# A change to a kernel

A Trainium2 kernel in raw Bass. Each change is traced through the code before it is run; then its result is given, and at the end why.

## The inputs

From the reference program:

~~~python
kernel_name = 'mk_xattn_ffn_d1_seqx_r2_4f4bd9'
~~~

The reference program's inputs, by name, type and shape:

~~~text
x: float32 [8, 512, 2048]
ctx_4096: float32 [8, 512, 2048]
L0_ffn_A_w: float32 [512, 2048]
L0_ffn_B_w: float32 [2048, 512]
L0_ffn_Wq_w: float32 [16, 2048]
L0_ffn_keys: float32 [64, 16]
~~~

## The kernel

This version passes the check below. Parts that the changes do not touch are left out, as marked.

~~~python
from contextlib import ExitStack
import numpy as np
import concourse.bass as bass
from concourse import mybir
F32 = mybir.dt.float32
F32R = mybir.dt.float32r
ALU = mybir.AluOpType
ACT = mybir.ActivationFunctionType
B, L, D = 8, 512, 2048
P = 128
CH = 512
GPB = D // CH
# ... lines 13 to 18 left out
NFFN, EXPERTS, RANK, RDIM, TOPE = 512, 64, 8, 16, 16
SCALING = 2.0
TOKENS = B * L
TT = TOKENS // P
KD = D // P
KN = NFFN // P
# ... lines 25 to 105 left out
def build_program(nc, x, ctx, a_w, b_w, wq_w, keys, tables, out):
    with ExitStack() as st:
# ... lines 108 to 115 left out
        def sem(name):
            return st.enter_context(nc.semaphore(name))
# ... lines 118 to 149 left out
        rows = [sb(f"rows{n}", [P, D]) for n in range(2)]
        xin, cin = sb("xin", [P, D // 2]), sb("cin", [P, D // 2])
        a_in = under("a_in", [P, KD, NFFN])
        a_lo, a_hi = sb("a_lo", [P, KD, NFFN], F32R), sb("a_hi", [P, KD, NFFN], F32R)
        rows += [sb(f"rows{n}", [P, D]) for n in range(2, RING)]
        xn, xt = sb("xn", [P, D]), sb("xt", [P, 2, KD, P], F32R)
        xt_full = xn[:].rearrange("p (q m n) -> p q m n", q=4, n=P)
        wq, keys4, q_sb = sb("wq", [P, KD, 32]), sb("keys4", [P, EXPERTS]), sb("q_sb", [P, P])
        best, best_neg, best_exp = sb("best", [P, TOPE]), sb("best_neg", [P, 1]), sb("best_exp", [P, TOPE])
        gate_sum, gate_inv = sb("gate_sum", [P, 1]), sb("gate_inv", [P, 1])
        scores, rest = sb("scores", [P, EXPERTS]), sb("rest", [P, EXPERTS])
        score_exp, gate = sb("score_exp", [P, EXPERTS]), sb("gate", [P, EXPERTS])
        zg = sb("zg", [P, NFFN])
        zt_hi, zt_lo = sb("zt_hi", [P, KN, P], F32R), sb("zt_lo", [P, KN, P], F32R)
        b_in = under("b_in", [P, 4, KN, 512])
        b_lo, b_hi = sb("b_lo", [P, 4, KN, 512], F32R), sb("b_hi", [P, 4, KN, 512], F32R)
        tp_ps = [ps(f"tp{n}", [P, 4, P]) for n in range(2)]
        z_ps, sc_ps, zt_ps = ps("z", [P, NFFN]), ps("score_sums", [P, 512]), ps("zt", [P, KN, P])
        out_ps = [ps(f"out{n}", [P, 512]) for n in range(2)]
        tp_ps.append(ps("tp2", [P, 4, P]))
        tp_ps.append(zt_ps)
        start_loaded = [sem(f"start_loaded{n}") for n in range(GPB)]
        tables_loaded, fwd_loaded, x0_half = sem("tables_loaded"), sem("fwd_loaded"), sem("x0_half")
        stat_loaded, stat_used = sem("stat_loaded"), sem("stat_used")
        stat_summed, near_done, norm_part = sem("stat_summed"), sem("near_done"), sem("norm_part")
        count_set, quarter_meant, quarter_used = sem("count_set"), sem("quarter_meant"), sem("quarter_used")
        norm_step, root_done, norm_ready = sem("norm_step"), sem("root_done"), sem("norm_ready")
        consts_set, off_summed, off_squared = sem("consts_set"), sem("off_summed"), sem("off_squared")
        x_loaded = [sem(f"x_loaded{n}") for n in range(2)]
        v_loaded, last_loaded, normed = sem("v_loaded"), sem("last_loaded"), sem("normed")
        v1_loaded = sem("v1_loaded")
        x_half, x_ready, v_half, v_ready = sem("x_half"), sem("x_ready"), sem("v_half"), sem("v_ready")
        evac_ready, evac_act, evac_dve, minus_done = sem("evac_ready"), sem("evac_act"), sem("evac_dve"), sem("minus_done")
        dc_scaled, dc_ready, dc_put = sem("dc_scaled"), sem("dc_ready"), sem("dc_put")
        w_copied, cyc_folded, edges_done = sem("w_copied"), sem("cyc_folded"), sem("edges_done")
        last_copied, z_part = sem("last_copied"), sem("z_part")
        half_set, norm2_step = sem("half_set"), sem("norm2_step")
        cin2_loaded, xin2_loaded = sem("cin2_loaded"), sem("xin2_loaded")
        pair_ready, prod_ready, add_done = sem("pair_ready"), sem("prod_ready"), sem("add_done")
        lag_ready, cos_copied, lag_folded, low_copied, corr_summed = (
            sem("lag_ready"), sem("cos_copied"), sem("lag_folded"), sem("low_copied"), sem("corr_summed"))
        topk_step = [sem(f"topk_step{t}") for t in range(CT)]
        exp_done, inv_done, picked = sem("exp_done"), sem("inv_done"), sem("picked")
        weighted, w_folded, first_folded = sem("weighted"), sem("w_folded"), sem("first_folded")
        even_copied, att_done, stored = sem("even_copied"), sem("att_done"), sem("stored")
        rows_loaded = [[sem(f"rows_loaded{n}_{h}") for h in range(2)] for n in range(RING)]
        small_loaded, xin_loaded, out_stored = sem("small_loaded"), sem("xin_loaded"), sem("out_stored")
        cin_loaded, c_added = sem("cin_loaded"), sem("c_added")
        part_loaded = [sem(f"part_loaded{n}") for n in range(PARTS)]
        part_hi, part_lo, pool_low = sem("part_hi"), sem("part_lo"), sem("pool_low")
        x2_added, stat2_step, root2_done, norm2_ready = (
# ... lines 201 to 206 stand in the diff
        tp_hi, tp_lo, tp_full = sem("tp_hi"), sem("tp_lo"), sem("tp_full")
        q_ready, q_copied, sc_ready, sc_copied = sem("q_ready"), sem("q_copied"), sem("sc_ready"), sem("sc_copied")
        route_step, gate_exp, gate_step, gate_ready = (
            sem("route_step"), sem("gate_exp"), sem("gate_step"), sem("gate_ready"))
        z_ready, zg_ready, zt_ready, zt_hi_done, zt_lo_done = (
            sem("z_ready"), sem("zg_ready"), sem("zt_ready"), sem("zt_hi_done"), sem("zt_lo_done"))
        out_ready, out_taken = sem("out_ready"), sem("out_taken")
        x_t = x.rearrange("b (j p) d -> b p j d", p=P)
        ctx_t = ctx.rearrange("b (j p) d -> b p j d", p=P)
        att_t = out.rearrange("b (j p) d -> b p j d", p=P)
        x_halves = x.rearrange("b l d -> (b l) d").rearrange("(h p) d -> h p d", p=P // 2)
        out_quarters, out_eighths = (out.rearrange("b l d -> (b l) d").rearrange("(h p) d -> h p d", p=P // n) for n in (4, 8))
        out_halves = out.rearrange("b l d -> (b l) d").rearrange("(h p) d -> h p d", p=P // 2)
        def at_tile(arr, t, pieces=2):
            return arr[bass.ds(pieces * t, pieces)].rearrange("h p d -> (h p) d")
        def quarter(r, off):
            return (3 + r + off) % GPB, (3 + r + off) // GPB
        def at_group(arr, k, r, off):
            q, later = quarter(r, off)
            return arr[bass.ds(k + later, 1), :, :, q * CH:(q + 1) * CH].rearrange("o p j c -> (o p) j c")
        def turned(l):
            return (pair_ps[:, 2, :], evac_ps[0][:], pair_ps[:, 3, :], evac_ps[1][:])[l]
        def turned_last(l):
            return (lag_ps[0][:], evac_ps[0][:], lag_ps[1][:], evac_ps[1][:])[l]
        def left_in(t):
            return evac_ps[t][:] if t < 2 else lag_ps[t - 2][:]
        def is_step(i, n):
            return isinstance(i, int) and i == n
        def evac_cyc(i, n):
            return n if is_step(i, 0) else 12 * i - 4 + n
        def evac_neg(i, n):
            return 4 + n if is_step(i, 0) else 12 * i + n
        def evac_wt(i, n):
            return 12 * i + 4 + n - (8 if is_step(i, GROUPS) else 0)
        def pair_x(i, n):
            return n if is_step(i, 0) else 8 * i - 6 + n
        def pair_w(i, n):
            return 8 * i - 4 + n - (2 if is_step(i, GROUPS) else 0)
        def pair_out(i, n):
            return 8 * i + n - (2 if is_step(i, GROUPS) else 0)
        def prod_x(i, n):
            return n if is_step(i, 0) else 6 * i - 4 + n
        def prod_w(i, n):
            return 6 * i - 2 + n - (2 if is_step(i, GROUPS) else 0)
        def corr_at(i, t, second):
            return 8 * i + 4 * (t // 2) + 2 * second + t % 2 + 1
        def topk_at(i, stage):
            return 6 * i + stage + 1
        def exp_at(i, t, small):
            return 8 * i + 4 * (t // 2) + 2 * small + t % 2 + 1
        W_BLOCKS = (2, 3, 0, 1)
        W_FOLDS = 12
        W_ORDER = (1, 0, 2, 3)
        LAST_ORDER = (1, 0, 3, 2)
        W_EDGES = 3
        CYC_FOLDS = 4
        def folded_of(g, t):
            return first_folded if g == GROUPS - 1 and t < 2 else w_folded
        NORM_OPS = LT
        NORM_PARTS = 1 + 2 * LT
        NORM_STEPS = LT + 1
        def steps(body):
            for i in range(GROUPS + 1):
                k, r = (i - 3) // GPB, (i - 3) % GPB
                body(k, r, i < GROUPS, i >= 1, i + 1 < GROUPS, k + 2 < B)
        def part_of(n, a, b):
            if n < 4:
                return a[:, 4 * n:4 * n + 4, :].rearrange("p m c -> p (m c)")
            return b[:, n - 4, :, :].rearrange("p m c -> p (m c)")
        HALVES = (slice(0, D // 2), slice(D // 2, D))
        cin2, xin2 = (p_f[:, 2 * n:2 * n + 2, :].rearrange("p t c -> p (t c)") for n in range(2))
        def partner(j):
            return j - j % RING + (j % RING ^ 1)
        def tile_count(k, j):
            return 16 * (k + j // RING + 1)
        def tp_at(t, q):
            return 4 * t + q
        def bank_of(t, q):
            return q % 2 if is_step(t, 0) else q
        def out_at(t, q):
            return 4 * t + q
        def z_bank(u):
            return out_ps[1] if is_step(u, 1) else z_ps
        def out_bank_of(u, q):
            return z_ps if is_step(u, 1) and q == 1 else out_ps[q % 2]
        def turned_z(u, low):
            return xt[:, low, 0:KN, :] if is_step(u, TT) else (zt_lo if low else zt_hi)[:]
        FIRST_SPREAD = 4
# ... lines 295 to 300 stand in the diff
            return later_tile(u) and spread(u + 2)
        def each_tile(eng, body):
            body(0, -1, 3, True, False, True)
            for r in range(RING):
                body(1 + r, 0, r, True, True, True)
            with eng.Fori(1, TT // RING - 1) as k:
                for r in range(RING):
                    body(RING * k + 1 + r, k, r, True, True, True)
            for r in range(RING):
                u = TT - RING + 1 + r
                body(u, TT // RING - 1, r, u < TT, True, u + 1 < TT)
        block = st.enter_context(nc.Block())
        @block.sync
        def _(sp):
            def load_x(k, r, off):
                sp.dma_start(xfs[(3 + r + off) % 2][:], at_group(x_t, k, r, off)).then_inc(x_loaded[(3 + r + off) % 2], 16)
            def load_v(k, r, off):
                sp.dma_start(vf[:], at_group(ctx_t, k, r, off)).then_inc(v_loaded, 16)
            def load_last(k, r, off):
                q, later = quarter(r, off)
                row = ctx[bass.ds(k + later, 1), LAST_ROW:LAST_ROW + 1, q * CH:(q + 1) * CH].rearrange("o p c -> (o p) c")
                sp.dma_start(v_last[:], row.broadcast_to((P, CH))).then_inc(last_loaded, 16)
            def load_stat(k, r, dst, signal):
                sp.dma_start(dst, x_t[bass.ds(k + 2, 1), :, :, r * CH:(r + 1) * CH]
                             .rearrange("o p j c -> (o p) j c")).then_inc(signal, 16)
            for q, buf in enumerate((e[:], pick[:], p_f[:], r_f[:, 4:8, :])):
                load_stat(-2, q, buf, start_loaded[q])
                if q == 1:
                    load_v(-1, 1, 0)
            sp.dma_start(fwd[:].rearrange("p n m -> p (n m)"), tables["fwd"]).then_inc(fwd_loaded, 16)
            sp.dma_start(ones[:], tables["ones"]).then_inc(fwd_loaded, 16)
            load_last(-1, 1, 0)
            load_stat(-1, 0, stat_in[:], stat_loaded)
            sp.dma_start(att_sb[:], at_group(ctx_t, -1, 1, 1)).then_inc(v1_loaded, 16)
            sp.dma_start(lags[:], tables["lags"]).then_inc(tables_loaded, 16)
            sp.dma_start(ident[:], tables["ident"]).then_inc(tables_loaded, 16)
            sp.dma_start(wts[:].rearrange("p n m -> p (n m)"), tables["wts"]).then_inc(tables_loaded, 16)
            sp.dma_start(back[:].rearrange("p n m -> p (n m)"), tables["back"]).then_inc(tables_loaded, 16)
            def body(k, r, a, b, f, s):
                i = 4 * k + 3 + r
                if is_step(i, 0):
                    sp.wait_ge(stat_used, LT * 2)
                    load_stat(-1, 1, stat_in[:], stat_loaded)
                if i + 2 < GROUPS:
                    sp.wait_ge(pair_ready, pair_x(i, 1) + 1)
# ... lines 346 to 391 left out
            def store_last(r):
                to = at_tile(out_eighths, TT - 1, 8)
                for q in range(4):
                    sp.wait_ge(out_taken, out_at(TT - 1, q) + 1)
# ... lines 396 to 402 left out
                    load_rows(0, 0, h)
                load_others(0, 0, 0)
                sp.wait_ge(v_ready, i + 1)
                for h in range(2):
                    load_rows(0, 1, h)
                sp.wait_ge(pair_ready, pair_x(i, 1) + 1)
                load_part(0)
                sp.wait_ge(evac_dve, 2 * i + 2)
                sp.wait_ge(dc_ready, i + 1)
                load_part(1)
                load_part(2)
                load_others(0, 0, 1)
                sp.wait_ge(prod_ready, prod_w(i, 3) + 1)
                sp.wait_ge(dc_put, i)
                load_part(3)
                load_others(0, 1, 0)
                sp.wait_ge(lag_ready, CT * GROUPS)
                sp.dma_start(cin2, at_tile(out_halves, partner(1))[:, HALVES[1]]).then_inc(cin2_loaded, 16)
                sp.dma_start(xin2, at_tile(x_halves, 1)[:, HALVES[1]]).then_inc(xin2_loaded, 16)
            def last_step(i):
                sp.wait_ge(evac_ready, evac_wt(i, 3) + 1)
                for h in range(2):
                    load_rows(0, 2, h)
                load_others(0, 2, 0)
                sp.wait_ge(prod_ready, prod_w(i, 1) + 1)
                for h in range(2):
                    load_rows(0, 3, h)
                sp.wait_ge(pair_ready, pair_w(i, 3) + 1)
                sp.dma_start(wq[:].rearrange("p m r -> p (m r)"), wq_w).then_inc(small_loaded, 16)
                sp.dma_start(keys4[:], keys).then_inc(small_loaded, 16)
                load_part(4)
                load_partner(0, 2, 1)
                sp.wait_ge(add_done, prod_w(i, 3) + 1)
                load_part(5)
                load_part(6)
                load_input(0, 2, 1)
                sp.wait_ge(pair_ready, pair_out(i, 1) + 1)
                load_part(7)
            steps(body)
            def store_turn(t, h):
                sp.wait_ge(xn_half, 2 * (t - FIRST_SPREAD) + h + 1)
                sp.dma_start(turn_rows[h], xn[:, h * (D // 2):(h + 1) * (D // 2)]).then_inc(turn_stored[h], 16)
            def load_turn(t, h):
                sp.wait_ge(turn_stored[h], 16 * (t - FIRST_SPREAD + 1))
                from_rows = turn_rows[h].rearrange("(c j) (b f) -> b j c f", c=4, b=4)
# ... lines 448 to 453 stand in the diff
                    load_rows(k, 3 + r, 1)
                if later_tile(u) and b:
                    load_others(k, 3 + r, 1)
                if later_tile(u + 1):
# ... lines 458 to 463 stand in the diff
                    store_half(u, r, 0)
                    if later_tile(u + 1):
                        sp.wait_ge(out_stored, 16 * (2 * u - 1))
                        load_rows(k, 4 + r, 0)
# ... lines 468 to 473 stand in the diff
                            load_turn(u + 2, h)
            each_tile(sp, tile_step)
            sp.wait_ge(out_stored, 2 * 16 * (TT + 1))
        @block.tensor
        def _(pe):
            def split_mm(out, lhs_hi, lhs_lo, rhs_hi, rhs_lo, start, stop):
                nc.tensor.matmul(out, lhs_hi, rhs_hi, start=start, stop=False)
                nc.tensor.matmul(out, lhs_hi, rhs_lo, start=False, stop=False)
                return nc.tensor.matmul(out, lhs_lo, rhs_hi, start=False, stop=stop)
            def turn_tile(t, q):
                if q == 0:
                    pe.wait_ge(xn_ready, t + 1)
                n = tp_at(t, q)
                if is_step(t, 0):
                    if q >= 2:
                        pe.wait_ge(tp_lo, n - 1)
                elif is_step(t, 1):
                    if q == 2:
                        pe.wait_ge(att_done, GROUPS)
                elif q == 3:
                    pe.wait_ge(zt_hi_done, t - 1)
                    pe.wait_ge(zt_lo_done, t - 1)
                for m in range(4):
                    last = nc.tensor.transpose(tp_ps[bank_of(t, q)][:, m, :], xn[:, (4 * q + m) * P:(4 * q + m + 1) * P], ident[:])
                last.then_inc(tp_ready, 1)
            def queries(t, q):
                if is_step(t, 0):
                    if q == 0:
                        pe.wait_ge(small_loaded, 32)
                elif q == 0:
                    pe.wait_ge(sc_copied, t)
                    pe.wait_ge(q_copied, t)
                pe.wait_ge(tp_full, tp_at(t, q) + 1)
                for j in range(4):
                    last = nc.tensor.matmul(sc_ps[32 * j:32 * j + 32, 0:P], wq[:, 4 * q + j, :], xt_full[:, q, j, :],
                                            start=q == 0, stop=q == 3)
                last.then_inc(q_ready, 1)
            pe.wait_ge(fwd_loaded, 32)
            def body(k, r, a, b, f, s):
                i = 4 * k + 3 + r
                v = att_sb if is_step(i, 1) else vf
                def ctx_cyclic():
                    pe.wait_ge(v_ready, i + 1)
                    for n, fold in enumerate((0, 3, 2, 1)):
                        if n < 2:
# ... lines 519 to 670 left out
                            second_corr()
                if is_step(i, GROUPS):
                    turn_tile(0, 0)
                    turn_tile(0, 1)
                if is_step(i, 1):
                    second_corr()
                if b:
                    pe.wait_ge(prod_ready, prod_w(i, 2) + 1)
                    pe.wait_ge(add_done, prod_w(i, 0) + 1)
                    for bank in (0, 1):
                        out_row(bank, 0)
                    pe.wait_ge(add_done, prod_w(i, 1) + 1)
                    for bank in (0, 1):
                        out_row(bank, 1)
                    pe.wait_ge(prod_ready, prod_w(i, 3) + 1)
                    for bank in (2, 3):
                        out_row(bank, 0)
                        out_row(bank, 1)
                    if is_step(i, GROUPS):
                        turn_tile(0, 2)
                        queries(0, 0)
                    pe.wait_ge(add_done, prod_w(i, 2) + 1)
                    pe.wait_ge(dc_put, i)
                    out_row(0, 2)
                    out_row(1, 2).then_inc(pair_ready, 1)
                    if is_step(i, GROUPS):
                        turn_tile(0, 3)
                        queries(0, 1)
                    pe.wait_ge(add_done, prod_w(i, 3) + 1)
                    out_row(2, 2)
                    out_row(3, 2).then_inc(pair_ready, 1)
            steps(body)
            def tile_step(u, k, r, a, b, f):
                def score_experts():
                    pe.wait_ge(q_copied, u + 1)
                    nc.tensor.matmul(sc_ps[:, P:P + EXPERTS], q_sb[:], keys4[:], start=True, stop=True).then_inc(sc_ready, 1)
                if is_step(u, 0):
                    queries(0, 2)
                    queries(0, 3)
                elif a and not is_step(u, 1):
                    if is_step(u, 2):
                        for q in range(4):
                            queries(u, q)
                    pe.wait_ge(tp_lo, tp_at(u, 3) + 1)
                def turn_z(t=u):
                    pe.wait_ge(zg_ready, t)
# ... lines 717 to 723 stand in the diff
                        pe.wait_ge(tp_hi, tp_at(u, 3) + 1)
                    if is_step(u, 2):
                        pe.wait_ge(out_taken, out_at(0, 1) + 1)
                    for kt in range(KD):
                        if (is_step(u, 0) or is_step(u, 1)) and kt % 4 == 0:
                            pe.wait_ge(tp_hi, tp_at(u, kt // 4) + 1)
                            pe.wait_ge(tp_lo, tp_at(u, kt // 4) + 1)
                        if is_step(u, 0) and kt == 8:
                            pe.wait_ge(tp_lo, tp_at(0, 3) + 1)
                            for q in range(4):
                                turn_tile(1, q)
                        if is_step(u, 1) and kt == 8:
                            for q in range(4):
                                queries(1, q)
                            pe.wait_ge(tp_lo, tp_at(1, 3) + 1)
                            turn_z()
                        if is_step(u, 0) and kt % 4 == 0:
                            pe.wait_ge(part_hi, kt // 4 + 1)
                            pe.wait_ge(part_lo, kt // 4 + 1)
                        if is_step(u, 0) and kt == 4:
                            score_experts()
                        last = split_mm(z_bank(u)[:], xt[:, 0, kt, :], xt[:, 1, kt, :], a_hi[:, kt, :], a_lo[:, kt, :],
                                        kt == 0, kt == KD - 1)
                        if is_step(u, 0) and kt in (3, 7, 11):
                            last.then_inc(z_part, 1)
                    last.then_inc(z_ready, 1)
                    if b:
                        score_experts()
                def out_bank(q):
                    if is_step(u, 1):
                        pe.wait_ge(part_hi, 4 + q + 1)
                        if q in (0, 2):
                            pe.wait_ge(pool_low, q // 2 + 1)
                        else:
                            pe.wait_ge(part_lo, 5 if q == 1 else 6)
                        if q == 3:
                            pe.wait_ge(zg_ready, 2)
                    if not (is_step(u, 1) and q != 2):
                        pe.wait_ge(out_taken, out_at(u - 1, q) - 1)
                    for m in range(KN):
                        last = split_mm(out_bank_of(u, q)[:], turned_z(u, 0)[:, m, :], turned_z(u, 1)[:, m, :],
                                        b_hi[:, q, m, :], b_lo[:, q, m, :], m == 0, m == KN - 1)
                    last.then_inc(out_ready, 1)
                if f and not (is_step(u, 0) or spread(u + 1)):
                    for q in range(4):
                        turn_tile(u + 1, q)
                if b:
# ... lines 771 to 773 left out
                    for q in range(4):
# ... lines 775 to 778 left out
                        if is_step(u, TT - 1) and q == 1:
                            turn_z(TT)
            each_tile(pe, tile_step)
        @block.vector
        def _(dve):
# ... lines 784 to 805 left out
            def first_normalizers():
# ... lines 807 to 809 left out
                nc.vector.tensor_tensor(near, near, root, ALU.mult).then_inc(norm_ready, 1)
                dve.wait_ge(norm_ready, 1)
                nc.vector.tensor_tensor(near, near, root, ALU.mult).then_inc(norm_ready, 1)
                dve.wait_ge(norm_ready, 2)
                nc.vector.scalar_tensor_tensor(rstd[:], near, 1.5, root, ALU.add, ALU.mult).then_inc(norm_ready, 1)
                dve.wait_ge(norm_ready, 3)
                nc.vector.tensor_tensor(shift[:], mv[:, :, 0], rstd[:], ALU.mult).then_inc(norm_ready, 1)
# ... lines 817 to 846 left out
            def tile_low(t, q):
                dve.wait_ge(tp_hi, tp_at(t, q) + 1)
                part = slice(4 * q, 4 * q + 4)
                nc.vector.tensor_tensor(xt[:, 1, part, :], tp_ps[bank_of(t, q)][:], xt[:, 0, part, :].bitcast(F32),
                                        ALU.subtract).then_inc(tp_lo, 1)
            def turn_spread(t, q):
                h, g = q // 2, q % 2
                if g == 0:
                    dve.wait_ge(turn_loaded[h], 64 * (t - FIRST_SPREAD + 1))
# ... lines 856 to 863 left out
            def tile_mean(t):
# ... lines 865 to 870 left out
                nc.vector.tensor_scalar(half2, mean2[:, 1:2], EPS, -0.5, ALU.add, ALU.mult).then_inc(stat2_step, 1)
                nc.vector.tensor_scalar(minus2, mean2[:, 0:1], -1.0, None, ALU.mult).then_inc(stat2_step, 1)
# ... lines 873 to 875 left out
            def body(k, r, a, b, f, s):
                i = 4 * k + 3 + r
                cur, before = (r + 1) % 2, r % 2
                def products(idx, pair, vs, cos_plus=0.0, sin_plus=0.0):
                    c_ps, s_ps = (pair_ps[:, 2 * pair + part, :].unsqueeze(1).broadcast_to((P, 2, CH)) for part in range(2))
                    slot = prod[:, pair, :, :]
                    if not (isinstance(idx, int) and idx < 2):
                        dve.wait_ge(add_done, idx - 1)
                    if cos_plus:
                        nc.vector.scalar_tensor_tensor(slot[:, 0:2, :], c_ps, cos_plus, vs[:, 0:2, :], ALU.add, ALU.mult)
                    else:
                        nc.vector.tensor_tensor(slot[:, 0:2, :], c_ps, vs[:, 0:2, :], ALU.mult)
                    if sin_plus:
                        op = nc.vector.scalar_tensor_tensor(slot[:, 2:4, :], s_ps, sin_plus, vs[:, 1:3, :], ALU.add, ALU.mult)
                    else:
                        op = nc.vector.tensor_tensor(slot[:, 2:4, :], s_ps, vs[:, 1:3, :], ALU.mult)
                    op.then_inc(prod_ready, 1)
                def evac_sin(n, i=i, cur=cur):
# ... lines 894 to 898 left out
                    nc.vector.scalar_tensor_tensor(v_neg[cur][:, 3 * n + 1, :], v_last[:], ones[:, n:n + 1], evac_ps[1][:],
                                                   ALU.mult, ALU.add).then_inc(evac_dve, 1)
# ... lines 901 to 933 left out
                def topk(t, stage):
# ... lines 935 to 937 left out
                    elif stage == 1:
                        dve.wait_ge(topk_step[t], topk_at(i, 0))
                        op = nc.vector.tensor_scalar(neg_max[:, t:t + 1], top[:, t, 0:1], -1.0, None, ALU.mult)
# ... lines 941 to 959 left out
                def pick_weights(t):
                    dve.wait_ge(topk_step[t], topk_at(i, 5))
                    nc.vector.scalar_tensor_tensor(e[:, t, :], left_in(t), NEG, e[:, t, :],
                                                   ALU.is_equal, ALU.mult).then_inc(picked, 1)
# ... lines 964 to 1101 left out
                        topk(3, 1)
                        topk(3, 2)
                        topk_stages((2, 3), (3,))
                    else:
                        topk_stages((0, 1), (0,))
                        if is_step(i, 0):
                            evac_sin(1)
                        topk_stages((0, 1), range(1, 6))
                        for t in (0, 1):
                            choose(t)
                        sums_of((2, 3))
                        topk_stages((2, 3), range(4))
                if is_step(i, GROUPS - 1):
                    choose_last()
                if b:
                    add_att()
                if s and r == 2 and k + 2 > 1:
                    later_sums(k + 2)
                if a and not is_step(i, GROUPS - 1):
                    choose_last()
                if is_step(i, GROUPS - 1):
                    half_statistics(0, 0, 0)
            steps(body)
            def tile_step(u, k, r, a, b, f):
                def route():
                    dve.wait_ge(sc_ready, u + 1)
                    nc.vector.tensor_copy(scores[:], sc_ps[:, P:P + EXPERTS]).then_inc(sc_copied, 1)
                    hold(sc_copied, u + 1)
                    nc.vector.max(best[:, 0:8], scores[:]).then_inc(route_step, 1)
                    dve.wait_ge(route_step, 5 * u + 1)
                    nc.vector.tensor_scalar(best_neg[:], best[:, 0:1], -1.0, None, ALU.mult).then_inc(route_step, 1)
                    nc.vector.match_replace(rest[:], best[:, 0:8], scores[:], NEG).then_inc(route_step, 1)
                    hold(route_step, 5 * u + 3)
                    nc.vector.max(best[:, 8:16], rest[:]).then_inc(route_step, 1)
                    hold(route_step, 5 * u + 4)
                    nc.vector.match_replace(rest[:], best[:, 8:16], rest[:], NEG).then_inc(route_step, 1)
                def gate_z():
                    dve.wait_ge(gate_exp, 2 * u + 2)
                    nc.vector.reciprocal(gate_inv[:], gate_sum[:]).then_inc(gate_step, 1)
                    dve.wait_ge(gate_step, 2 * u + 1)
                    dve.wait_ge(route_step, 5 * u + 5)
                    nc.vector.tensor_scalar(gate[:], rest[:], NEG, gate_inv[:], ALU.is_equal, ALU.mult).then_inc(gate_step, 1)
                    dve.wait_ge(gate_step, 2 * u + 2)
                    nc.vector.tensor_tensor(gate[:], gate[:], score_exp[:], ALU.mult).then_inc(gate_ready, 1)
                    dve.wait_ge(gate_ready, u + 1)
# ... lines 1147 to 1155 stand in the diff
                    nc.vector.scalar_tensor_tensor(rows[r][:, cols], out_bank_of(u, q)[:], SCALING, rows[r][:, cols],
                                                   ALU.mult, ALU.add).then_inc(out_taken, 1)
                def zt_low(t=u):
                    dve.wait_ge(zt_hi_done, t)
                    nc.vector.tensor_tensor(turned_z(t, 1), zt_ps[:], turned_z(t, 0).bitcast(F32), ALU.subtract).then_inc(zt_lo_done, 1)
                if is_step(u, 0):
                    route()
                    tile_low(1, 0)
                    half_statistics(2, 2, 0)
                    tile_low(1, 1)
                    half_statistics(2, 2, 1)
                    tile_low(1, 2)
                    tile_mean(2)
                    gate_z()
                    tile_low(1, 3)
                    invert_root(2)
                    return
                if is_step(u, 1):
                    zt_low()
                    part_low(5)
                    route()
                    part_low(7)
                    add_out(0)
                    tile_low(2, 0)
                    tile_low(2, 1)
                    gate_z()
                    add_out(1)
                    tile_low(2, 2)
                    tile_low(2, 3)
                    half_statistics(3, 3, 0)
                    add_out(2)
                    half_statistics(3, 3, 1)
                    tile_mean(3)
# ... lines 1189 to 1194 stand in the diff
                    for q in range(4):
                        turn_spread(u + 1, q)
                if later_tile(u):
                    half_statistics(u + 2, (r + 3) % RING, 0)
                if a:
                    route()
                if f:
                    tile_low(u + 1, 0)
                add_out(0)
                if f:
                    tile_low(u + 1, 1)
                if later_tile(u):
                    half_statistics(u + 2, (r + 3) % RING, 1)
                    tile_mean(u + 2)
                if a:
                    gate_z()
                add_out(1)
                if f:
                    tile_low(u + 1, 2)
                    tile_low(u + 1, 3)
                if is_step(u, TT - 1):
                    zt_low(TT)
                add_out(2)
                if later_tile(u):
                    invert_root(u + 2)
                add_out(3)
            each_tile(dve, tile_step)
        @block.scalar
        def _(act):
            def norm(k, r, off, tiles, src=None):
                for j in tiles:
                    t = slice(j, j + 1)
                    part = xfs[(3 + r + off) % 2][:, j, :]
                    nc.scalar.activation(part, part if src is None else src[:, j, :], ACT.Identity, bias=shift[:, t], scale=rstd[:, t]).then_inc(normed, 1)
            def norm_inputs(k, r, off):
                g = 4 * k + 3 + r + off
                act.wait_ge(x_loaded[g % 2], 16 * (g // 2))
                act.wait_ge(norm_ready, NORM_OPS * (k + quarter(r, off)[1]) + NORM_OPS)
            def row_sums(g):
                act.wait_ge(stat_loaded, 16 * (g + 1))
                if g % GPB == 0:
                    act.wait_ge(norm_step, NORM_STEPS * (g // GPB) + LT)
                for j in range(LT):
                    nc.scalar.activation(stat_in[:, j, :], stat_in[:, j, :], ACT.Copy, scale=1.0 / D,
                                         accum_out=sum_x[:, j, g % GPB:g % GPB + 1]).then_inc(stat_summed, 1)
# ... lines 1240 to 1242 left out
            def row_squares(g):
                act.wait_ge(stat_summed, LT * (g + 1 - GPB))
                act.wait_ge(near_done, g // GPB)
                for j in range(LT):
                    nc.scalar.activation(stat_in[:, j, :], stat_in[:, j, :], ACT.Square, bias=sum_x[:, j, GPB:GPB + 1], scale=float(D),
# ... lines 1248 to 1260 left out
            def root(m):
                mv, y = norm_x
                act.wait_ge(norm_step, NORM_STEPS * m + LT)
                nc.scalar.activation(y[:, :, 0], mv[:, :, 1], ACT.Identity, bias=consts[:, 0:1],
                                     scale=-0.5 if m < 2 else -0.5 / D).then_inc(root_done, 1)
# ... lines 1266 to 1268 left out
            def off_squares(m):
# ... lines 1270 to 1272 left out
                nc.scalar.activation(square_x[:, :, GPB], total_x[:, 0, :], ACT.Copy, scale=-float(D)).then_inc(off_squared, 1)
# ... lines 1274 to 1294 left out
            def tile_high(t, q):
                n = tp_at(t, q)
# ... lines 1297 to 1500 left out
            def tile_step(u, k, r, a, b, f):
# ... lines 1502 to 1506 left out
                def zt_high():
                    act.wait_ge(zt_ready, u)
                    if is_step(u, TT):
                        act.wait_ge(z_ready, TT)
                    elif not is_step(u, 1):
                        act.wait_ge(out_ready, out_at(u - 2, 3) + 1)
                    nc.scalar.activation(turned_z(u, 0), zt_ps[:], ACT.Copy).then_inc(zt_hi_done, 1)
# ... lines 1514 to 1522 left out
                if is_step(u, 0):
# ... lines 1524 to 1526 left out
                    for q in range(4):
                        n = tp_at(1, q)
# ... lines 1529 to 1571 left out
        def _(pool):
            def begin_fold_x(g):
                xf = xfs[g % 2]
                pool.wait_ge(normed, LT * g + LT)
                if isinstance(g, int) and g < 3:
# ... lines 1577 to 1615 left out
            def loads_at(t, h):
                return 16 * (2 * t + h + 1) if isinstance(t, int) and t < 2 else 16 * (2 * t + h)
# ... lines 1618 to 1692 left out
                    add_half(0, 0, 0, 0)
                if f:
                    if b:
                        end_fold_x(i + 1)
                    if not is_step(i, 0):
                        begin_fold_v(i + 1)
                if b:
                    if not is_step(i, 1):
                        pool.wait_ge(pair_ready, pair_out(i - 1, 1) + 1)
                    for n in range(4):
                        blk = W_BLOCKS[n]
                        if is_step(i, 1) and n == 2:
                            pool.wait_ge(quarter_used, LT)
                        add_products(prod_w(i, n), n % 2, r_f[:, 2 * blk:2 * blk + 2, :])
                        if n == (1 if is_step(i, 1) else 0) and f:
                            middle_fold_v(i + 1)
                        if n == 1 and is_step(i, GROUPS):
                            add_partner(2, 0, 2, 0)
                        if n == 2 and f:
                            third_fold_v(i + 1)
                if is_step(i, GROUPS - 1):
                    add_half(0, 0, 0, 1)
                if is_step(i, GROUPS):
                    add_input(2, 0, 2, 0)
                    add_half(2, 0, 2, 1)
                if f and not is_step(i, 0):
                    end_fold_v(i + 1)
            steps(body)
            def tile_step(u, k, r, a, b, f):
                def pool_part_low(n):
                    pool.wait_ge(part_hi, n + 1)
                    nc.gpsimd.tensor_tensor(part_of(n, a_lo, b_lo), part_of(n, a_in, b_in), part_of(n, a_hi, b_hi).bitcast(F32),
                                            ALU.subtract).then_inc(pool_low, 1)
                if is_step(u, 0):
                    pool_part_low(4)
                if later_tile(u) and not is_step(u, 0):
                    for h in range(2):
                        add_half(u + 2, k, 3 + r, h)
                        if is_step(u, 1) and h == 0:
                            pool_part_low(6)
            each_tile(pool, tile_step)
_INS = ["x", "ctx_4096", "L0_ffn_A_w", "L0_ffn_B_w", "L0_ffn_Wq_w", "L0_ffn_keys"]
def laid_out(name, a):
    if name in _INS[:2]:
        return a[:, ROWS, :]
# ... lines 1738 to 1744 stand in the diff
        return wide.reshape(P, KD * 32)
    tall = np.zeros((4, 32, EXPERTS), a.dtype)
    tall[:, :RDIM] = a.T
    return tall.reshape(P, EXPERTS)
def kernel(**inputs):
    import numpy as _np
    import concourse.bacc as _bacc
    from concourse import mybir as _mybir
    from concourse.bass_utils import run_bass_kernel_spmd as _run
    nc = _bacc.Bacc("TRN2", target_bir_lowering=False, num_devices=1)
    arrays, args, tabs = {}, [], {}
    for name in _INS:
        a = _np.ascontiguousarray(laid_out(name, _np.asarray(inputs[name])))
        arrays[f"in_{name}_dram"] = a
        args.append(nc.dram_tensor(f"in_{name}_dram", a.shape, _mybir.dt.from_np(a.dtype), kind="ExternalInput").ap())
    for name, a in transform_tables().items():
        arrays[f"table_{name}_dram"] = a
        tabs[name] = nc.dram_tensor(f"table_{name}_dram", a.shape, _mybir.dt.float32, kind="ExternalInput").ap()
    out = nc.dram_tensor("out_0_dram", (B, L, D), _mybir.dt.float32, kind="ExternalOutput").ap()
    build_program(nc, *args, tabs, out)
    r = _run(nc, [arrays], core_ids=[0])
    return _np.ascontiguousarray(r.results[0]["out_0_dram"][:, _np.argsort(ROWS), :])
~~~

## The check

Each version is built for the chip and then run in the instruction-level simulator with its race detector on. The run must end, and the outputs must be finite and agree with the reference within bounds. A version can fail by a data race, a semaphore race, a deadlock, NaN or inf, wrong values, a read of memory that it has not written, or a refusal by the build. The simulator fills memory that was never written with NaN and refuses most reads of bytes that still belong to an earlier tile.

## Change 1, to the kernel above

~~~diff
--- before.py
+++ after.py
@@ -201,6 +201,8 @@
             sem("x2_added"), sem("stat2_step"), sem("root2_done"), sem("norm2_ready"))
         xn_ready, tp_ready = sem("xn_ready"), sem("tp_ready")
         xn_half = sem("xn_half")
+        z_stored, z_loaded = sem("z_stored"), sem("z_loaded")
+        z_rows = nc.dram_tensor("z_rows", (P, NFFN), F32, kind="Internal").ap()
         turn_stored = [sem(f"turn_stored{h}") for h in range(2)]
         turn_loaded = [sem(f"turn_loaded{h}") for h in range(2)]
         turn_rows = nc.dram_tensor("turn_rows", (2, P, D // 2), F32, kind="Internal").ap()
@@ -295,6 +297,8 @@
         SPREAD = P // 4
         def spread(t):
             return not (isinstance(t, int) and t < FIRST_SPREAD)
+        def spread_z(n):
+            return not (isinstance(n, int) and (n < FIRST_SPREAD or n >= TT))
         def later_tile(u):
             return not (isinstance(u, int) and u + 2 >= TT)
         def ahead(u):
@@ -448,6 +452,15 @@
                 to = xn[:, h * (D // 2):(h + 1) * (D // 2)].rearrange("p (c f) -> p c f", c=4)
                 for b in range(4):
                     sp.dma_start(to[SPREAD * b:SPREAD * (b + 1)], from_rows[b]).then_inc(turn_loaded[h], 16)
+            def store_z(n):
+                sp.wait_ge(zg_ready, n)
+                rows_of = zg[:].rearrange("p (b f) -> p b f", b=4)
+                for c in range(4):
+                    sp.dma_start(z_rows.rearrange("(b j) (c f) -> c j b f", b=4, c=4)[c],
+                                 rows_of[SPREAD * c:SPREAD * (c + 1)]).then_inc(z_stored, 16)
+            def load_z(n):
+                sp.wait_ge(z_stored, 64 * (n - FIRST_SPREAD + 1))
+                sp.dma_start(zg[:], z_rows).then_inc(z_loaded, 16)
             def tile_step(u, k, r, a, b, f):
                 if later_tile(u) and not (isinstance(u, int) and u < 2):
                     sp.wait_ge(out_stored, 16 * (2 * u - 2))
@@ -458,6 +471,8 @@
                     load_others(k, 4 + r, 0)
                 if is_step(u, 1):
                     sp.wait_ge(stored, 16 * GROUPS)
+                if a and spread_z(u + 1):
+                    store_z(u + 1)
                 if is_step(u, TT):
                     store_last(r)
                 elif b:
@@ -468,6 +483,8 @@
                     if ahead(u):
                         for h in range(2):
                             store_turn(u + 2, h)
+                    if spread_z(u + 1):
+                        load_z(u + 1)
                     store_half(u, r, 1)
                     if ahead(u):
                         for h in range(2):
@@ -717,7 +734,7 @@
                     for m in range(KN):
                         last = nc.tensor.transpose(zt_ps[:, m, :], zg[:, m * P:(m + 1) * P], ident[:])
                     last.then_inc(zt_ready, 1)
-                if b and not (is_step(u, 1) or is_step(u, TT)):
+                if b and not (is_step(u, 1) or is_step(u, TT) or spread_z(u)):
                     turn_z()
                 if a:
                     if not (is_step(u, 0) or is_step(u, 1)):
@@ -1147,9 +1164,15 @@
                     dve.wait_ge(z_ready, u + 1)
                     if b:
                         dve.wait_ge(zt_ready, u)
-                    nc.vector.tensor_tensor(zg[:].rearrange("p (e r) -> p e r", r=RANK),
-                                            z_bank(u)[:].rearrange("p (e r) -> p e r", r=RANK),
-                                            gate[:].unsqueeze(2).broadcast_to((P, EXPERTS, RANK)), ALU.mult).then_inc(zg_ready, 1)
+                    if spread_z(u + 1):
+                        nc.vector.tensor_tensor(zg[:].rearrange("p (e r) -> p e r", r=RANK),
+                                                z_bank(u)[:].rearrange("p (e r) -> p e r", r=RANK),
+                                                gate[:].unsqueeze(2).broadcast_to((P, EXPERTS, RANK)), ALU.mult).then_inc(zg_ready, 1)
+                    else:
+                        nc.vector.tensor_tensor(zg[:].rearrange("p (m b e r) -> p b m e r", b=4, m=KN, r=RANK),
+                                                z_bank(u)[:].rearrange("p (b m e r) -> p b m e r", b=4, m=KN, r=RANK),
+                                                gate[:].rearrange("p (b m e) -> p b m e", b=4, m=KN).unsqueeze(4)
+                                                .broadcast_to((P, 4, KN, SPREAD // RANK, RANK)), ALU.mult).then_inc(zg_ready, 1)
                 def add_out(q):
                     cols = slice(q * 512, (q + 1) * 512)
                     dve.wait_ge(out_ready, out_at(u - 1, q) + 1)
@@ -1189,6 +1212,16 @@
                     add_out(3)
                     invert_root(3)
                     return
+                if spread_z(u):
+                    dve.wait_ge(z_loaded, 16 * (u - FIRST_SPREAD + 1))
+                    dve.wait_ge(tp_lo, tp_at(u, 3) + 1)
+                    nc.vector.transpose(zt_ps[:].rearrange("p m (c j) -> p m c j", c=4),
+                                        zg[:].rearrange("p (c m i) -> p m c i", c=4, m=KN)).then_inc(zt_ready, 1)
+                if spread_z(u):
+                    dve.wait_ge(z_loaded, 16 * (u - FIRST_SPREAD + 1))
+                    dve.wait_ge(tp_lo, tp_at(u, 3) + 1)
+                    nc.vector.transpose(zt_ps[:].rearrange("p m (c j) -> p m c j", c=4),
+                                        zg[:].rearrange("p (c m i) -> p m c i", c=4, m=KN)).then_inc(zt_ready, 1)
                 if not is_step(u, TT):
                     zt_low()
                 if f and spread(u + 1):
@@ -1738,7 +1771,7 @@
     if name == "L0_ffn_A_w":
         return a.reshape(NFFN, 4, 4, 4, P // 4).transpose(2, 1, 4, 3, 0).reshape(4, P, D)
     if name == "L0_ffn_B_w":
-        return a.reshape(4, 512, KN, P).transpose(0, 3, 2, 1).reshape(4, P, D)
+        return a.reshape(4, 512, 4, KN, P // 4).transpose(0, 2, 4, 3, 1).reshape(4, P, D)
     if name == "L0_ffn_Wq_w":
         wide = np.zeros((P, KD, 32), a.dtype)
         wide[:, :, :RDIM] = a.reshape(RDIM, 4, KD, P // 4).transpose(1, 3, 2, 0).reshape(P, KD, RDIM)
~~~

### Trace

1. Hunks in order.
 - New semaphores `z_stored`, `z_loaded` and a DRAM tensor `z_rows` (128 by 512, fp32).
 - `spread_z(n)`: true for a symbolic n, and for an int n from 4 to TT-1 = 31.
 - SP gains `store_z` (four DMAs, 64 counts) and `load_z` (one DMA, 16 counts, back into `zg`).
 - SP's `tile_step` calls `store_z(u + 1)` and later `load_z(u + 1)`.
 - PE drops `turn_z()` when `spread_z(u)` holds.
 - DVE's `gate_z` writes `zg` plainly for spread tiles and permuted otherwise.
 - DVE's `tile_step` gains two `if spread_z(u):` blocks that transpose `zg` into `zt_ps` and increment `zt_ready`.
 - The host layout of B changes.

2. Does the new feature order agree with B? In the non-spread form, feature 128b+32m+i goes to column 128m+32b+i of `zg`. PE's transpose of block m puts it on partition 32b+i. The B layout `reshape(4, 512, 4, KN, 32).transpose(0, 2, 4, 3, 1)` gives partition (b, i), then m, then 512. These agree.

3. Does the spread form agree too? `store_z` slice c writes `z_rows` row 32b+j, column 128c+f from `zg` row 32c+j, column 128b+f. Both sides have shape (32, 4, 128). After `load_z`, partition 32b+j holds feature 128b+f of token 32c+j at column 128c+f. The 32-by-32 block transpose with f = 32m+i puts it on partition 32b+i at [m, 32c+j]. That is feature 128b+32m+i of token 32c+j, so the values match B.

4. Is the destination legal? The Trainium skill gives VectorE 4-byte writes into PSUM, and `zt_ps` with KN = 4 and P = 128 fp32 is 2 KiB, one bank. VectorE transposes 32 by 32 blocks, which is what the views ask for. The only tensor input is `zg` in SBUF.

5. DRAM round trip, first trip. At u = 3 DVE's `gate_z` writes `zg` and brings `zg_ready` to 4. SP's `store_z(4)` waits `zg_ready >= 4`, and its four DMAs bring `z_stored` to 64. `load_z(4)` waits 64·1 before overwriting `zg`, so all four reads and the DRAM writes are over. `z_loaded` reaches 16, and DVE at u = 4 waits 16·1. For n = 5 the store waits `zg_ready >= 5`, which follows DVE's pass through u = 4, so the DMA groups of two tiles do not mix. The last spread tile is n = 31: 64·28 and 16·28, consistent.

6. Is there a circular wait? `gate_z` at u needs `z_ready` u+1, the gate values and `zt_ready` u. The load's own wait is only on the stores. DVE's wait on `tp_lo` at `tp_at(u, 3) + 1` = 4u+4 is on its own earlier `tile_low(u, 3)`, issued in step u-1. No cycle shows.

7. The transposes. The block
 `nc.vector.transpose(zt_ps[:]..., zg[:]...).then_inc(zt_ready, 1)`
 stands twice, each under its own `if spread_z(u):`, with the same waits `z_loaded` 16·(u-3) and `tp_lo` 4u+4. Are the two exclusive? No: the conditions are the same, so both run for each spread u. The question is who consumes `zt_ready`.

8. ACT's `zt_high` has `act.wait_ge(zt_ready, u)`, then reads `zt_ps[:]` into `turned_z(u, 0)` and increments `zt_hi_done`. PE supplies the counts for u = 1, 2, 3, so `zt_ready` is 3 when u = 4 begins. The first transpose at u = 4 makes it 4, and ACT's wait of 4 is met. ACT's other wait there is `out_ready` at `out_at(2, 3) + 1` = 12, concerning the output matmuls of earlier work; it cannot hold for the second transpose.

9. What of the second transpose at u = 4? Its waits are already satisfied by the first block's, so it is issued directly behind the first. It writes all of `zt_ps` while ACT may be reading that same bank. Does DVE wait for ACT before writing? `zt_low` has `dve.wait_ge(zt_hi_done, t)`, but it comes after both blocks. Does ACT wait for count 5? No, it asks for 4. No edge exists in either direction.

10. By the Trainium skill, a ScalarE read and a VectorE write of one PSUM bank and quadrant at the same time is a collision that the chip does not arbitrate. Equal bytes being written twice does not make the access ordered.

11. Middle trip, u = 5. After u = 4 the count is 5, so ACT's wait of 5 is already met before either transpose for tile 5. ACT can read `zt_ps` with stale content, or during `zt_low` or the new write. Each later tile adds another surplus: after tile 31's two DVE transposes the count is 3 + 2·28 = 59 against a needed 31.

12. Last trip, u = 32. PE's `turn_z(TT)` should supply count 32, but that value was passed long before. ACT also waits `z_ready >= TT`, which follows from PE's z matmuls and not from `turn_z(TT)`. So the final read of `zt_ps` is not ordered with PE's transpose either. `gate_z`'s wait `zt_ready >= u` is likewise met by the first transpose alone.

13. Would it hang? Surplus increments only loosen `wait_ge`, so nothing blocks. Would values go wrong? Stale reads from tile 5 on are possible, but the unordered pair at tile 4 comes first.

14. Weighing. The layout, the DMA round trip and the operands hold. The repeated transpose writes `zt_ps` after the increment that releases ACT's read of it, with nothing between them, on every schedule. The surplus counts then loosen all later waits. The forecast is a data race on the `zt_ps` bank at tile 4; wrong values come behind it, and a report on the semaphore is less likely as the first.

Verdict before the run: it fails with a data race (chance of passing: 3 in 100).

### Result

The version failed with a data race.

~~~text
RaceCondition: Single-core race (core 0)
WRITE(zt) without proper synchronization with prior op WRITE(zt) which is DVE instruction #2833, but this WRITE is only synchronized with DVE instructions through #2831.
Prior Instruction I-11566 : DVE StreamTranspose wait:S[tp_lo]>=20 out=[dt.float32@zt_set:[[512, 128], [1, 512]]] in=[dt.float32@zg_set:[[512, 128], [32, 4], [128, 4], [1, 32]]]  update:S[zt_ready]++1
Current Instruction I-11569 : DVE StreamTranspose wait:S[tp_lo]>=20 out=[dt.float32@zt_set:[[512, 128], [1, 512]]] in=[dt.float32@zg_set:[[512, 128], [32, 4], [128, 4], [1, 32]]]  update:S[zt_ready]++1
~~~

## Trying a fix

Steps 7 and 9 found it: both writes of `zt` are the doubled `nc.vector.transpose` at u = 4, whose `tp_lo` wait is 4u+4 = 20. The first is DVE #2833; the second is synchronized only through #2831. One copy must go, which also restores one `zt_ready` count per tile.

~~~diff
--- before.py
+++ after.py
@@ -1218,9 +1218,4 @@
                     nc.vector.transpose(zt_ps[:].rearrange("p m (c j) -> p m c j", c=4),
                                         zg[:].rearrange("p (c m i) -> p m c i", c=4, m=KN)).then_inc(zt_ready, 1)
-                if spread_z(u):
-                    dve.wait_ge(z_loaded, 16 * (u - FIRST_SPREAD + 1))
-                    dve.wait_ge(tp_lo, tp_at(u, 3) + 1)
-                    nc.vector.transpose(zt_ps[:].rearrange("p m (c j) -> p m c j", c=4),
-                                        zg[:].rearrange("p (c m i) -> p m c i", c=4, m=KN)).then_inc(zt_ready, 1)
                 if not is_step(u, TT):
                     zt_low()
~~~

One transpose per spread tile leaves `zt_ready` at 3 + 28 = 31 after u = 31, and the PE transpose for TT makes it 32, so the waits of ACT and `gate_z` are exact again. The remaining copy waits for `z_loaded` and for the last `tp_lo` on that bank. The risk left is a second fault hidden behind the first, in the DRAM trip or in the permuted layout; both were recounted in the trace and agree. Chance of passing: 94 in 100.

The patched version passed the check.

The run confirms that one transpose per spread tile passes the check, so the DRAM trip and the layout held in it too; the patched version was not run on a chip. The patch cures the fault and gives up no overlap and no part of the change. "Steps 7 and 9 found it" is too wide: step 7 found the doubled block, but step 9 set its second write against ACT's read, and neither named the two DVE writes.

## Why change 1 failed

The deciding rule comes from the message: a DVE write over an earlier DVE write needs synchronization that reaches the earlier one, and a place later on the same engine is not counted. Both waits of the second copy are already met by the first copy's, and the first transpose raises neither `z_loaded` nor `tp_lo`; it raises `zt_ready`, on which the second does not wait. The next `zt_hi_done` wait, in `zt_low`, comes after both.

Before the change, PE's `turn_z` wrote `zt_ps` once per tile. Its `zg_ready` wait stood behind DVE's `zt_low` of the tile before, which itself waits for ACT's `zt_hi_done`.

On a chip. This kernel was not run on a chip.

The trace in hindsight. Step 7 decided it, finding the same block under the same condition twice. The pair was another, though: steps 8 to 10 and 14 set the second transpose against ACT's read of `zt_ps`, while the message names the two DVE writes. Step 9 saw the second copy's waits "already satisfied" but asked only about ACT.

Step 12 is false in "met by the first transpose alone": that holds at u = 4 only. At u = 5 the count is already 5 before either transpose, and from there on the surplus meets the wait. Step 11 is also false in "during `zt_low`": tile 5's `zt_low` waits for ACT's `zt_hi_done` of 5, and tile 4's writes the low part that the output matmuls at u = 4 read, which ACT's `out_ready` wait of 16 at u = 5 covers (the wait of PE on that low part is in left-out lines).

The use of `zt_high` in steps 8, 11 and 12 rests on left-out call lines. The ACT race and the stale reads were not shown by a run; the patched version lacks the second write behind the first and the surplus increments behind the other.

To carry over, for the check. When a change adds an instruction on an engine other than PE that writes a buffer, check its nearest earlier writer on the same engine too, and look for an explicit drain between them or a wait that reaches it, on a count raised by this writer or by something ordered after it; a repeated block also leaves a surplus increment that loosens later waits.
